# A change to a kernel

A Trainium2 kernel in Tile. Each change is traced through the code before it is run; then its result is given, and at the end why.

## The kernel

This version passes the check below. Parts that the changes do not touch are left out, as marked.

~~~python
from contextlib import ExitStack
from itertools import chain
import concourse.bass as bass
import concourse.tile as tile
from concourse import mybir
from concourse._compat import with_exitstack
from concourse.masks import make_identity
F32 = mybir.dt.float32
I32 = mybir.dt.int32
AF = mybir.ActivationFunctionType
ALU = mybir.AluOpType
AX = mybir.AxisListType
PSUM = bass.MemoryType.PSUM
DRAM = bass.MemoryType.DRAM
P = 128
GROUPS = 32
GN_EPS = 1e-5
CH = 1024
MM = 512
HALF = P // 2
PAD = 2
Z_LOW, Z_HIGH = 1e-25, 1e25
PRODUCT, HOP, SLOT, PACE, ENDPACE, AHEAD = 0.86, 1.7, 0.7, 3.2, 1.5, 4
BQ, BK, BX, BP, CONVB, BD, DSKIP, MAINB, CONVW, ALOG = 0, 1, 2, 3, 4, 5, 6, 7, 8, 12
# ... lines 25 to 41 left out
):
    nc = tc.nc
    B, C, H, W = x.shape
    L = H * W
    NCH = L // CH
    NST = vecs.shape[1] - ALOG
    KC = 4
    SG, NI = 32, P // 32
    NTAP = xhat.shape[1]
    HP, WP = H + 2 * PAD, W + 2 * PAD
    NJT = L // P
    NM = L // MM
    TPM = MM // P
    RPM = MM // W
    scale = float(C) ** -0.5
    xf = x.rearrange("b c h w -> b c (h w)")
    of = out.rearrange("b c h w -> b c (h w)")
    const = ctx.enter_context(tc.tile_pool(name="const", bufs=1))
    small = ctx.enter_context(tc.tile_pool(name="small", bufs=2))
    dram = ctx.enter_context(tc.tile_pool(name="dram", bufs=2, space=DRAM))
    ps = ctx.enter_context(tc.tile_pool(name="ps", bufs=1, space=PSUM))
    pools, ready = {}, set()
    zparts = dram.tile([4, B * NM, MM], F32, tag="zparts", bufs=1, name="zparts")
    def bank(tag, name):
        return pools.get(tag, ps).tile([P, MM], F32, tag=tag, name=name)
    vec = const.tile([P, ALOG + NST], F32, name="vec")
    nc.scalar.dma_start(vec, vecs)
    wv = const.tile([P, C], F32, name="wv")
    nc.scalar.dma_start(wv, mats[:, 2, :])
    setup = ExitStack()
    early = setup.enter_context(tc.tile_pool(name="early", bufs=1))
    wm = early.tile([P, 4, C], F32, name="wm")
    nc.scalar.dma_start(wm, mats[:, :4, :])
    wback = const.tile([P, 2, C], F32, name="wback")
# ... lines 76 to 78 left out
    m3 = const.tile([P, main_w.shape[1], C], F32, name="m3")
    nc.scalar.dma_start(m3, main_w)
    ident = const.tile([P, P], F32, name="ident")
    make_identity(nc, ident)
    ones = const.tile([P, P], F32, name="ones")
    nc.gpsimd.memset(ones, 1.0)
    mhalf = const.tile([P, 1], F32, name="mhalf")
    nc.gpsimd.memset(mhalf, -0.5)
    gcols = const.tile([P, 2, 32], F32, name="gcols")
    nc.gpsimd.memset(gcols, 0.0)
    gsz = C // GROUPS
    def col(i):
        return vec[:, i : i + 1]
    ssm_sb = early.tile([P, 3, HALF], F32, name="ssm_sb")
    nc.scalar.dma_start(ssm_sb, ssm)
    bdiag = const.tile([P, 3, C], F32, name="bdiag")
# ... lines 95 to 98 left out
    NK, NQ = P // SG, NST // NI
    a_neg = const.tile([P, NK * NQ], F32, name="a_neg")
    with tc.tile_pool(name="rates", bufs=1) as tmp:
        every = tmp.tile([P, NK, NQ, NI], F32, name="every")
# ... lines 103 to 108 left out
        mine = tmp.tile([P, NI], F32, name="mine")
# ... lines 110 to 118 left out
    sel = const.tile([P, SG], F32, name="sel")
# ... lines 120 to 122 left out
    skip = const.tile([P, P], F32, name="skip")
    nc.vector.tensor_scalar(skip, ident, col(DSKIP), None, ALU.mult)
    wqk = const.tile([P, C], F32, name="wqk")
    bqk = const.tile([P, 1], F32, name="bqk")
    bv_c = const.tile([P, 1], F32, name="bv_c")
    nc.scalar.dma_start(bv_c, bv.rearrange("o c -> c o"))
    with tc.tile_pool(name="qk", bufs=1) as tmp:
        wt = tmp.tile([P, 2, C], F32, name="wt")
        for m in range(2):
            pw = bank("sa"[m], f"pw{m}")[:, :C]
            nc.tensor.transpose(pw, wm[:, m, :], ident)
            nc.vector.tensor_copy(wt[:, m, :], pw)
        pw = bank("z", "pwqk")
        nc.tensor.matmul(pw[:, :C], wt[:, 0, :], wt[:, 1, :], start=True, stop=True)
        nc.vector.tensor_scalar(wqk, pw[:, :C], scale, None, ALU.mult)
        pw = bank("s", "pbqk")
        nc.tensor.matmul(pw[:, 0:1], wt[:, 1, :], col(BQ), start=True, stop=True)
        nc.vector.tensor_scalar(bqk, pw[:, 0:1], scale, None, ALU.mult)
    zsel = const.tile([P, 1], F32, name="zsel")
    nc.vector.tensor_reduce(zsel, ident[:, 0:P:32], AX.X, ALU.add)
    wtap = const.tile([P, KC, C], F32, name="wtap")
    edge = const.tile([P, KC - 1], F32, name="edge")
    cbias = small.tile([P, 1], F32, tag="cbias", bufs=1, name="cbias")
    for k in range(KC):
        ptap = bank("saz"[k % 3], f"ptap{k}")[:, :C]
        nc.tensor.matmul(
            ptap, col(CONVW + k).to_broadcast([P, P]), ident, start=True, stop=True
        )
        nc.vector.tensor_tensor(wtap[:, k, :], wm[:, 3, :], ptap, ALU.mult)
    for t in range(KC - 1):
        nc.vector.tensor_reduce(
# ... lines 154 to 159 left out
    hbias = const.tile([P, 1], F32, name="hbias")
    nc.vector.tensor_scalar(hbias, cbias, 0.5, None, ALU.mult)
    cw = const.tile([P, NTAP, C], F32, name="cw")
    def build_conv_weights(tmp):
        xx_sb = tmp.tile([P, NTAP, C], F32, name="xx_sb")
        nc.sync.dma_start(xx_sb, xhat)
        id_sb = tmp.tile([P, C], F32, name="id_sb")
        nc.sync.dma_start(id_sb, identity)
        picked = tmp.tile([P, 2, NTAP, C // 2], F32, name="picked")
        for n, (which, table, inds) in enumerate((("xx", wxx, indsxx), ("id", wid, indsid))):
            nr, oc = table.shape[1], table.shape[2]
            acc = picked[:, n]
            one = cw.rearrange("p k c -> p (k c)")[:, : NTAP * oc]
            one = one.rearrange("p (k o) -> p k o", o=oc)
            tab = tmp.tile([P, nr, oc], F32, name=f"tab{which}")
            nc.sync.dma_start(tab, table)
            ii = tmp.tile([P, NTAP], I32, name=f"ii{which}")
            nc.sync.dma_start(ii, inds.to_broadcast([P, NTAP]))
            fi = tmp.tile([P, NTAP], F32, name=f"fi{which}")
            nc.vector.tensor_copy(fi, ii)
            ng = tmp.tile([P, NTAP], F32, name=f"ng{which}")
            nc.vector.tensor_scalar(ng, fi, 0.0, float(nr), ALU.is_lt, ALU.mult)
            nc.vector.tensor_tensor(fi, fi, ng, ALU.add)
            nc.vector.tensor_scalar(fi, fi, 0.0, float(nr - 1), ALU.max, ALU.min)
            for r in range(nr):
                hit = tmp.tile([P, NTAP], F32, name=f"hit{which}{r}")
                nc.vector.tensor_scalar(hit, fi, float(r), None, ALU.is_equal)
                hit_b = hit.unsqueeze(2).to_broadcast([P, NTAP, oc])
                tab_b = tab[:, r : r + 1, :].to_broadcast([P, NTAP, oc])
                if r == 0:
                    nc.vector.tensor_tensor(acc, tab_b, hit_b, ALU.mult)
                else:
                    nc.vector.tensor_tensor(one, tab_b, hit_b, ALU.mult)
                    nc.vector.tensor_tensor(acc, acc, one, ALU.add)
                yield HOP
        for t in range(2):
            def every(ap):
                return ap.rearrange("p k (o t) -> p k o t", t=2)[:, :, :, t]
            idb = id_sb.rearrange("p (o t) -> p o t", t=2)[:, :, t].unsqueeze(1)
            idb = idb.to_broadcast([P, NTAP, C // 2])
            nc.vector.tensor_tensor(every(xx_sb), every(xx_sb), picked[:, 0], ALU.mult)
            nc.vector.tensor_tensor(every(cw), picked[:, 1], idb, ALU.mult)
            yield HOP
        nc.vector.tensor_tensor(cw, cw, xx_sb, ALU.add)
    ASIZE, VSIZE = (H + 4) * (W + 4), (H + 2) * (W + 2)
    NRING = 8
    gn_work = const.tile([P, 2, 2 * 32], F32, name="gn_work")
    gn_sums = const.tile([P, 2, 32 // gsz], F32, name="gn_sums")
    def stats_tile(name):
        return small.tile([P, NM, 6], F32, tag=f"gn_st{name[0]}", name=f"st_{name}")
    def group_norm(st, name):
        def tile(tag, *shape):
            return small.tile([P, *shape], F32, tag=f"gn_{tag}", name=f"{tag}_{name}")
        nc.vector.bn_aggr(gcols[:, :, 0], st.rearrange("p a b -> p (a b)"))
        turned, after = gn_work[:, 0], gn_work[:, 1]
        nc.vector.transpose(turned, gcols.rearrange("p a b -> p (a b)"))
        means, vars_ = (
            turned[:, r * 32 : (r + 1) * 32].rearrange("p (g s) -> p g s", s=gsz) for r in range(2)
        )
        var, mean = (
            after[:, r * 32 : (r + 1) * 32].rearrange("p (g s) -> p g s", s=gsz) for r in range(2)
        )
        total = gn_sums[:, 0]
        nc.vector.tensor_reduce(total, means, AX.X, ALU.add)
        wide = total.unsqueeze(2).to_broadcast([P, 32 // gsz, gsz])
        nc.vector.tensor_scalar(mean, wide, -1.0 / gsz, None, ALU.mult)
        nc.vector.tensor_tensor(means, means, mean, ALU.add)
        nc.vector.tensor_tensor(means, means, means, ALU.mult)
        nc.vector.tensor_tensor(means, means, vars_, ALU.add)
        total = gn_sums[:, 1]
        nc.vector.tensor_reduce(total, means, AX.X, ALU.add)
        wide = total.unsqueeze(2).to_broadcast([P, 32 // gsz, gsz])
        nc.vector.tensor_scalar(var, wide, 1.0 / gsz, GN_EPS, ALU.mult, ALU.add)
        back = tile("back", 2, 32)
        nc.vector.transpose(back.rearrange("p a b -> p (a b)"), after)
        rs, nb = tile("rs", 1), tile("nb", 1)
        nc.gpsimd.tensor_tensor(rs, back[:, 0, 0:1], mhalf, ALU.pow)
        nc.gpsimd.tensor_tensor(nb, back[:, 1, 0:1], rs, ALU.mult)
        yield HOP
        return rs, nb
    def normalise(dst, src, gn):
        nc.scalar.activation(dst, src, AF.Identity, scale=gn[0], bias=gn[1])
    def attention_start(b, xs):
        st = stats_tile(f"a{b}")
        for i in range(NM):
            nc.vector.bn_stats(st[:, i, :], xs[:, bass.ts(i, MM)])
            yield 0.0
        return (yield from group_norm(st, f"a{b}"))
    def attention(b, xs, gn, st, safe):
        xn = pools["big"].tile([P, ASIZE], F32, tag="A", name=f"xn0_{b}")[:, :L]
        v = pools["big"].tile([P, VSIZE], F32, tag="V", name=f"v_{b}")
        v = v[:, : NJT * C].rearrange("p (j c) -> p j c", c=C)
        pvs = {}
        def piece(i):
            cut = bass.ts(i, L // 4)
            normalise(xn[:, cut], xs[:, cut], gn)
        def keys(i):
            pvs[i] = bank("saz"[i % 3], f"pv_{b}_{i}").rearrange("p (t c) -> p t c", c=C)
            for t in range(TPM):
                nc.tensor.matmul(
                    pvs[i][:, t, :], xn[:, bass.ts(i * TPM + t, P)], wv, start=True, stop=True
                )
        piece(0)
        yield HOP / 2
        for i in range(NM):
            if i % 2 == 0 and i // 2 + 1 < 4:
                piece(i // 2 + 1)
            keys(i)
            yield 2.4
            if i > 0:
                nc.scalar.copy(v[:, (i - 1) * TPM : i * TPM, :], pvs.pop(i - 1))
        nc.scalar.copy(v[:, (NM - 1) * TPM :, :], pvs.pop(NM - 1))
        ring = pools["big"].tile([P, NRING, MM], F32, tag="xt", name=f"pt_{b}")
        later = {}
        rq, acc, zp, mb = {}, {}, {}, {}
        N = NM * NJT
        def after(u, n, f, *args):
            later.setdefault(u + n, []).append((f, args))
        def queries(blk):
            pr = bank("s", f"pr_{b}_{blk}")
            nc.tensor.matmul(pr, wqk, xn[:, bass.ts(blk, MM)], start=True, stop=True)
            rq[blk] = pools["bg"].tile([P, MM], F32, tag="r", name=f"r_{b}_{blk}")
            nc.scalar.activation(rq[blk], pr, AF.Identity, bias=bqk)
        def row_max(blk):
            part = small.tile([P, TPM, NM], F32, tag="part", name=f"part_{b}_{blk}")
# ... lines 285 to 292 left out
            m = small.tile([P, TPM], F32, tag="rmax", name=f"rmax_{b}_{blk}")
# ... lines 294 to 296 left out
            mb[blk] = pools["bg"].tile([P, MM], F32, tag="w", bufs=4, name=f"mb_{b}_{blk}")
            nc.scalar.copy(mb[blk], pb)
        def spread(dst, cols):
            for t in range(TPM):
                nc.tensor.matmul(
                    dst[:, bass.ts(t, P)], cols[:, t : t + 1].to_broadcast([P, P]), ident,
                    start=True, stop=True,
                )
        def scores(u):
            blk, j = divmod(u, NJT)
            sc = bank(("s", "s2")[u % 2], f"sc_{b}_{u}")
            nc.tensor.matmul(sc, xn[:, bass.ts(j, P)], rq[blk], start=True, stop=True)
            pt = ring[:, u % NRING, :]
            if safe:
                nc.vector.tensor_tensor(pt, sc, mb[blk], ALU.subtract)
                nc.scalar.activation(pt, pt, AF.Exp)
            else:
                nc.scalar.activation(pt, sc, AF.Exp)
        def values(u):
            blk, j = divmod(u, NJT)
            if j == 0:
                acc[blk] = bank("a", f"acc_{b}_{blk}")
            nc.tensor.matmul(
                acc[blk], v[:, j, :], ring[:, u % NRING, :], start=j == 0, stop=j == NJT - 1
            )
        def sums(u):
            blk, j = divmod(u, NJT)
            if j == 3:
                zp[blk] = bank("z", f"zp_{b}_{blk}")
            for g in range(4):
                nc.tensor.matmul(
                    zp[blk][g * 32 : (g + 1) * 32, :], ones[:, :32],
                    ring[:, (u - 3 + g) % NRING, :], start=j == 3, stop=j == NJT - 1,
                    tile_position=(0, g * 32), skip_group_check=True,
                )
        state = {}
        def evict(blk):
            zs = pools["bg"].tile([P, MM], F32, tag="zs", bufs=1, name=f"zs_{b}_{blk}")
            nc.scalar.copy(zs, zp.pop(blk))
            raw = pools["bg"].tile([P, MM], F32, tag="raw", bufs=1, name=f"raw_{b}_{blk}")
            nc.scalar.copy(raw, acc.pop(blk))
            nc.sync.dma_start(zparts[:, b * NM + blk, :], zs[0:P:32, :])
            state[blk] = raw, zs
        def turn(blk):
            raw, zs = state[blk]
            pb = bank("z", f"pzb_{b}_{blk}")
            nc.tensor.matmul(pb, zsel.to_broadcast([P, P]), zs, start=True, stop=True)
            state[blk] = raw, pb
        def settle(blk):
            raw, pb = state.pop(blk)
            cut = bass.ts(blk, MM)
            nc.vector.reciprocal(pb, pb)
            nc.vector.tensor_tensor(pb, raw, pb, ALU.mult)
            nc.vector.scalar_tensor_tensor(xs[:, cut], pb, bv_c, xs[:, cut], ALU.add, ALU.add)
            nc.vector.bn_stats(st[:, blk, :], xs[:, cut])
        queries(0)
        yield HOP
        for u in range(N + 2):
            blk, j = divmod(u, NJT)
            cost = 0.0
            if u < N:
                if safe and j == 0:
                    row_max(blk)
                scores(u)
                cost += PRODUCT
            w = u - 2
            if 0 <= w < N:
                values(w)
                cost += PRODUCT
                d = w % NJT
                if d == 3:
                    after(u, 2, sums, w)
                elif d % 4 == 3:
                    sums(w)
                    cost += PRODUCT
                if d == NJT - 1:
                    evict(blk - 1)
                    if blk < NM:
                        after(u, 1, turn, blk - 1)
                        after(u, 3, settle, blk - 1)
                    else:
                        turn(blk - 1)
                        yield PRODUCT
                        settle(blk - 1)
                        break
            if j == 17 and blk + 1 < NM:
                queries(blk + 1)
                cost += PRODUCT
            for f, args in later.pop(u, ()):
                f(*args)
                cost += PRODUCT
            yield cost or HOP
    def conv(b, xs, tag, st, weights, k, finish, name, residual=False):
        pad = k // 2
        hp, wp = H + 2 * pad, W + 2 * pad
        size = {"A": ASIZE, "V": VSIZE}[tag]
        xp = pools["big"].tile([P, size], F32, tag=tag, name=f"xp{name}_{b}")
        xp = xp[:, : hp * wp].rearrange("p (h w) -> p h w", w=wp)
        nc.gpsimd.memset(xp[:, :pad, :], 0.0)
        nc.gpsimd.memset(xp[:, hp - pad :, :], 0.0)
        nc.gpsimd.memset(xp[:, pad : hp - pad, :pad], 0.0)
        nc.gpsimd.memset(xp[:, pad : hp - pad, wp - pad :], 0.0)
        gn = yield from group_norm(st, f"{name}{b}")
        xh = xs.rearrange("p (h w) -> p h w", w=W)
        def piece(i):
            h0, h1 = i * H // 4, (i + 1) * H // 4
            normalise(xp[:, pad + h0 : pad + h1, pad : pad + W], xh[:, h0:h1, :], gn)
        piece(0)
        yield HOP / 2
        piece(1)
        done = None
        for i in range(NM):
            if i < 2:
                piece(2 + i)
            acc = bank("saz"[i % 3], f"pc{name}_{b}_{i}")
            for t in range(k * k):
                dy, dx = divmod(t, k)
                y = i * RPM + dy
                nc.tensor.matmul(
                    acc.rearrange("p (r w) -> p r w", w=W), weights[:, t, :],
                    xp[:, y : y + RPM, dx : dx + W],
                    start=t == 0, stop=t == k * k - 1 and not residual,
                )
                if t == 2 and done is not None:
                    finish(*done)
                if t % 3 == 2:
                    yield 3 * PRODUCT
            if residual:
                nc.tensor.matmul(acc, ident, xs[:, bass.ts(i, MM)], start=False, stop=True)
            yield PRODUCT
            done = i, acc
        yield HOP
        finish(*done)
    def scan_prep(b, xs, st, mats4):
        bc, dd, dxd, xcd, xsd = mats4
        pad = KC - 1
        xn = pools["big"].tile([P, VSIZE], F32, tag="V", name=f"xn2_{b}")
        nc.gpsimd.memset(xn[:, :pad], 0.0)
        nc.gpsimd.memset(xn[:, pad + L : 2 * pad + L], 0.0)
        gn = yield from group_norm(st, f"s{b}")
        def piece(i):
            cut = slice(i * L // 4, (i + 1) * L // 4)
            normalise(xn[:, pad + cut.start : pad + cut.stop], xs[:, cut], gn)
            nc.sync.dma_start(xsd[:, cut], xs[:, cut])
        piece(0)
        piece(3)
        yield HOP
        return scan_operands(b, xn, mats4, piece)
    def scan_operands(b, xn, mats4, piece):
        bc, dd, dxd, xcd, xsd = mats4
        pad = KC - 1
        HM = NM // 2
        xc = pools["big"].tile([P, ASIZE], F32, tag="A", name=f"xc_{b}")[:, :L]
        delta = pools["big"].tile([P, L], F32, tag="xt", name=f"delta_{b}")
        pts, ths, pzs, pbs, us, late = {}, {}, {}, {}, {}, {}
        def taps(i, *ks):
            if ks[0] == 0:
                pts[i] = bank("s", f"pt_{b}_{i}")
            pt = pts[i]
            t = i * MM
            for k in ks:
                lo = L + 2 * pad - 1 - k - t - (MM - 1)
                views = (xn[:, t + k : t + k + MM], xn[:, lo : lo + MM][:, ::-1])
                for d, view in enumerate(views):
                    r = slice(d * HALF, (d + 1) * HALF)
                    nc.tensor.matmul(
                        pt[r, :], wtap[:, k, r], view,
                        start=k == 0, stop=k == KC - 1,
                        tile_position=(0, d * HALF), skip_group_check=True,
                    )
                    if i == 0 and k == 0:
                        nc.tensor.matmul(
                            pt[r, : pad], ident[:, r], edge, start=False, stop=False,
                            tile_position=(0, d * HALF), skip_group_check=True,
                        )
        def halves(i):
            pt = pts.pop(i)
            nc.scalar.activation(xc[:, bass.ts(i, MM)], pt, AF.Identity, scale=0.5, bias=hbias)
            ths[i] = pools["bg"].tile([P, MM], F32, tag="w", bufs=4, name=f"th_{b}_{i}")
            nc.scalar.activation(ths[i], pt, AF.Tanh, scale=0.5, bias=hbias)
        def silu(i):
            cut = bass.ts(i, MM)
            nc.vector.scalar_tensor_tensor(
                xc[:, cut], ths.pop(i), 1.0, xc[:, cut], ALU.add, ALU.mult
            )
            if i % 2:
                c = i // 2
                nc.sync.dma_start(xcd[c], xc[:, bass.ts(c, CH)])
        def product(i, m, tag):
            pb = bank(tag, f"pb{m}_{b}_{i}")
            nc.tensor.matmul(pb, bdiag[:, m, :], xc[:, bass.ts(i, MM)], start=True, stop=True)
            return pb
        def row(i, m):
            bs = pools["bg"].tile([P, MM], F32, tag="w", bufs=4, name=f"bs{m}_{b}_{i}")
            nc.scalar.copy(bs, pbs.pop((i, m)))
            c, h = divmod(i, CH // MM)
            nc.sync.dma_start(bc[m - 1][c][:, bass.ts(h, MM)], bs)
        def softplus(i):
            pz = pzs[i]
            nc.scalar.activation(delta[:, bass.ts(i, MM)], pz, AF.Relu, bias=col(BD))
            nc.scalar.activation(pz, pz, AF.Abs, bias=col(BD))
        def digits(i):
            cut = bass.ts(i, MM)
            pz, u = pzs.pop(i), us[i]
            nc.vector.scalar_tensor_tensor(pz, u, 1.0, pz, ALU.subtract, ALU.subtract)
            nc.vector.tensor_tensor(delta[:, cut], delta[:, cut], pz, ALU.subtract)
        def join(c):
            for i in range(c * CH // MM, (c + 1) * CH // MM):
                cut = bass.ts(i, MM)
                nc.vector.tensor_tensor(delta[:, cut], delta[:, cut], us.pop(i), ALU.add)
            nc.sync.dma_start(dd[c], delta[:, bass.ts(c, CH)])
        def drives(c):
            if c == NCH // 2:
                late["dx"] = pools["big"].tile([P, VSIZE], F32, tag="V", name=f"dx_{b}")
            cut = bass.ts(c, CH)
            dx = late.get("dx", xc)[:, cut]
            nc.gpsimd.tensor_tensor(dx, delta[:, cut], xc[:, cut], ALU.mult)
            nc.sync.dma_start(dxd[c], dx)
        def delta_product(i):
            pzs[i] = product(i, 0, ("z", "s2")[i % 2])
        def row_product(i, m):
            pbs[i, m] = product(i, m, "a")
        def exp(i):
            nc.scalar.activation(pzs[i], pzs[i], AF.Exp, scale=-1.0)
            tag = ("r", "r", "raw", "zs")[i % 4]
            us[i] = pools["bg"].tile(
                [P, MM], F32, tag=tag, bufs=2 if tag == "r" else 1, name=f"u1_{b}_{i}"
            )
            nc.scalar.activation(us[i], pzs[i], AF.Identity, bias=ones[:, 0:1])
        def logs(i):
            for n in range(i, i + HM):
                nc.scalar.activation(us[n], us[n], AF.Ln)
        slots = {}
        def at(slot, f, *args):
            slots.setdefault(slot, []).append((f, args))
        EVERY = 5
        for i in range(NM):
# ... lines 534 to 544 left out
            at(t + 13, digits, i)
            at(t + 13, row, i, 2)
        for i in (0, HM):
            t = EVERY * (i + HM - 1) + 15
            at(t, logs, i)
            for n, c in enumerate(range(i * MM // CH, (i + HM) * MM // CH)):
                at(t + 1 + n, join, c)
                at(t + 3 + n, drives, c)
            at(t + 3 + HM * MM // CH, ready.add, (b, i + HM))
        at(1, piece, 1)
        at(2, piece, 2)
        for t in range(max(slots) + 1):
            for f, args in slots.get(t, ()):
                f(*args)
            yield SLOT
        ready.add((b, "all"))
    KG = NK // 2
    TICKS = NCH * 2 * NQ * KG
    def scan_core(mats4, ynds, before, widen, result):
        ticks = [
            (b, c, d, q, g) for b in range(B)
            for c in range(NCH) for d in range(2) for q in range(NQ) for g in range(KG)
        ]
        rows, rep, dbs, hcs, hold, yacc, xcs, last = {}, {}, {}, {}, {}, {}, {}, {}
        das = {}
        def to_pool(i):
            return i % 5 in (1, 3) if ticks[i][0] + 1 < B else i % 3 == 2
        def at(i):
            b, c, d, q, g = ticks[i]
            n = (d * KG + g) * NQ + q
            return slice(n, n + 1)
        def load(i):
            b, c, d, q, g = ticks[i]
            (bmat, cmat), dd, dxd, xcd, _ = mats4[b]
            if q == 0:
                for name, src in (("de", dd), ("dx", dxd)):
                    t = pools["rep"].tile([P, CH], F32, tag=name, name=f"{name}_{b}_{c}_{d}_{g}")
                    k = d * KG + g
                    src = src[c, k * SG : (k + 1) * SG].unsqueeze(1)
                    nc.sync.dma_start(t, src.to_broadcast([SG, NI, CH]))
                    rep[name, b, c, d, g] = t
            if g == 0:
                for name, src in (("b", bmat), ("c", cmat)):
                    t = pools["rows"].tile([P, CH], F32, tag=name, name=f"{name}r_{b}_{c}_{d}_{q}")
                    n = d * NST + q * NI
                    nc.sync.dma_start(t, src[c, n : n + NI].unsqueeze(0).to_broadcast([SG, NI, CH]))
                    rows[name, b, c, d, q] = t
            if d == 0 and q == NQ - 2 and g == 0:
                xcs[b, c] = pools["rows"].tile([P, CH], F32, tag="xc", bufs=1, name=f"xcr_{b}_{c}")
                nc.sync.dma_start(xcs[b, c], xcd[c])
        def decay(i, h):
# ... lines 596 to 602 left out
            da = pool.tile([P, size], F32, tag="da", bufs=2 if size == CH else 3, name=f"da_{i}_{h}")
# ... lines 604 to 607 left out
        def drive(i):
            b, c, d, q, g = ticks[i]
            dbs[i] = pools["rows"].tile([P, CH], F32, tag="db", name=f"db_{i}")
            nc.gpsimd.tensor_tensor(dbs[i], rep["dx", b, c, d, g], rows["b", b, c, d, q], ALU.mult)
        def recur(i):
            b, c, d, q, g = ticks[i]
            hc = pools["hc"].tile([P, CH], F32, tag="hc", name=f"hc_{i}")
# ... lines 615 to 626 left out
        def keep(i):
            b, c, d, q, g = ticks[i]
            if i not in hold:
                return
            end = hold.pop(i)
            if b not in last:
                last[b] = small.tile([P, NK * NQ], F32, tag="last", name=f"last_{b}")
            if c + 1 < NCH:
                nc.scalar.copy(last[b][:, at(i)], end)
        def weigh(i):
            b, c, d, q, g = ticks[i]
            if to_pool(i):
                nc.gpsimd.tensor_tensor(hcs[i], hcs[i], rows["c", b, c, d, q], ALU.mult)
        def collect(i):
# ... lines 641 to 672 left out
            ys = pools["bg"].tile([P, MM], F32, tag="ys", name=f"ys_{b}_{c}_{d}")
# ... lines 674 to 677 left out
        def do(step, i, *args):
            if 0 <= i < n:
                step(i, *args)
        for i in range(-AHEAD, n + 4):
# ... lines 682 to 699 left out
            yield i
    def scan_end(b, xs, st, yt, pieces):
        for i in pieces:
            cut = bass.ts(i, MM)
            po = bank("saz"[i % 3], f"po_{b}_{i}")
            nc.tensor.matmul(po, ident, xs[:, cut], start=True, stop=False)
            nc.tensor.matmul(po, wback[:, i % 2, :], yt[:, cut], start=False, stop=True)
            yield 2 * PRODUCT
            nc.scalar.activation(xs[:, cut], po, AF.Identity, bias=col(BP))
            yield PRODUCT
            nc.vector.bn_stats(st[:, i, :], xs[:, cut])
    def program(safe):
        mats4, ynds, xss, ends = {}, {}, {}, {}
        ready.clear()
        def start(b, after=0):
            for _ in range(after):
                yield 0.0
            xss[b] = pools["big"].tile([P, L], F32, tag="xf", name=f"x_{b}")
            for c in range(NCH):
                nc.sync.dma_start(xss[b][:, bass.ts(c, CH)], xf[b][:, bass.ts(c, CH)])
                yield 0.0
            for _ in range(after):
                yield 0.0
            return (yield from attention_start(b, xss[b]))
        def front(b, gn):
            xs = xss[b]
            st = stats_tile(f"e{b}")
            yield from attention(b, xs, gn, st, safe)
            st2 = stats_tile(f"s{b}")
            def add(i, acc):
                cut = bass.ts(i, MM)
                nc.vector.tensor_tensor(xs[:, cut], acc, xs[:, cut], ALU.add)
                nc.vector.bn_stats(st2[:, i, :], xs[:, cut])
            yield from conv(b, xs, "A", st, cw, 5, add, "e")
            def mat(name):
                return dram.tile([NCH, P, CH], F32, tag=name, name=f"{name}_{b}")
            mats4[b] = (
                [mat("bm"), mat("cm")], mat("dd"), mat("dxd"), mat("xcd"),
                dram.tile([P, L], F32, tag="xsd", bufs=B, name=f"xsd_{b}"),
            )
            ynds[b] = dram.tile([NM, P, MM], F32, tag="ynd", bufs=B, name=f"ynd_{b}")
            operands = yield from scan_prep(b, xs, st2, mats4[b])
            if b + 1 < B:
                return (yield from both(operands, start(b + 1, 10)))
            yield from operands
        def stage(b, pieces, done):
            if b not in ends:
                xs = pools["big"].tile([P, L], F32, tag=("xt", "xf")[b % 2], name=f"xt_{b}")
                yt = pools["big"].tile([P, ASIZE], F32, tag="A", name=f"yt_{b}")
                ends[b] = xs, stats_tile(f"m{b}"), yt
                for c in range(NCH):
                    nc.sync.dma_start(xs[:, bass.ts(c, CH)], mats4[b][4][:, bass.ts(c, CH)])
                    yield HOP
            while (b, done) not in ready:
                yield HOP
            for i in pieces:
                r = slice(0, P) if done != "lower" else slice(i % 2 * HALF, (i % 2 + 1) * HALF)
                nc.sync.dma_start(ends[b][2][r, bass.ts(i, MM)], ynds[b][i][r, :])
                yield HOP
        def end(b, pieces):
            xs, st, yt = ends[b]
            yield from scan_end(b, xs, st, yt, pieces)
        def back(b):
            xs, st, _ = ends[b]
            def put(i, acc):
                cut = bass.ts(i, MM)
                if b + 1 < B:
                    to = pools["bg"].tile([P, MM], F32, tag="w", bufs=4, name=f"o_{b}_{i}")
                    nc.scalar.activation(to, acc, AF.Identity, bias=col(MAINB))
                else:
                    to = xs[:, cut]
                    nc.vector.scalar_tensor_tensor(to, acc, col(MAINB), to, ALU.add, ALU.add)
                nc.sync.dma_start(of[b][:, cut], to)
            yield from conv(b, xs, "V", st, m3, 3, put, "m", residual=b + 1 < B)
        def both(*gens):
            gens, last = list(gens), None
            while gens:
                for g in list(gens):
                    try:
                        yield next(g)
                    except StopIteration as stop:
                        gens.remove(g)
                        last = stop.value if stop.value is not None else last
            return last
        PER = CH // MM
        inner, last = range(PER, NM - PER), range(NM - PER, NM)
        def images(gn):
            for b in range(B):
                gn = yield from front(b, gn)
            for a in range(B - 1):
                yield from stage(a, range(NM), "scan")
                yield from end(a, range(NM))
                yield from back(a)
            for pieces, done in ((inner, "inner"), (last, "last")):
                yield from stage(B - 1, pieces, done)
                yield from end(B - 1, pieces)
            yield from stage(B - 1, range(PER), "lower")
            ready.add((B - 1, "staged"))
        with ExitStack() as es, tc.manual_schedule():
            pools["big"] = es.enter_context(tc.tile_pool(name=f"big{safe}", bufs=1))
            pools["bg"] = es.enter_context(tc.tile_pool(name=f"bg{safe}", bufs=2))
            banks = ExitStack()
            pools["s2"] = banks.enter_context(tc.tile_pool(name=f"narrow{safe}", bufs=1, space=PSUM))
            pools.pop("wide", None)
            def widen():
                def swap():
                    banks.close()
                    pools["wide"] = es.enter_context(
                        tc.tile_pool(name=f"wide{safe}", bufs=1, space=PSUM)
                    )
                    del pools["s2"]
                return swap if (B - 1, "all") in ready else None
            first = start(0)
            while True:
                try:
                    next(first)
                except StopIteration as stop:
                    work = images(stop.value)
                    break
            if not safe:
                with tc.tile_pool(name="tables", bufs=1) as tmp:
                    for _ in build_conv_weights(tmp):
                        next(work)
            pools["rep"] = es.enter_context(tc.tile_pool(name=f"rep{safe}", bufs=3))
            pools["rows"] = es.enter_context(tc.tile_pool(name=f"rows{safe}", bufs=3))
            pools["hc"] = es.enter_context(tc.tile_pool(name=f"hc{safe}", bufs=6))
            pace = PACE
            def before(b):
                nonlocal pace
                while (b, NM // 2) not in ready:
                    next(work)
                if b + 1 == B:
                    pace = ENDPACE
            def result():
                while (B - 1, "staged") not in ready:
                    next(work)
                return ends[B - 1][2]
            credit = 0.0
            for i in scan_core(mats4, ynds, before, widen, result):
                if i % TICKS == 6 and i > TICKS:
                    ready.add((i // TICKS - 1, "scan"))
                if i == B * TICKS - TICKS // NCH + 6:
                    ready.update({(B - 1, "inner"), (B - 1, "lower")})
                if i == B * TICKS - TICKS // NCH // 2 + 6:
                    ready.add((B - 1, "last"))
                credit = min(credit + pace / 2, pace)
                while credit > 0:
                    credit -= next(work, pace)
            for _ in work:
                pass
            for _ in chain(end(B - 1, range(PER)), back(B - 1)):
                pass
    program(False)
    NZ = B * NM * TPM
    with tc.tile_pool(name="fit", bufs=1) as tmp:
        zt = tmp.tile([NZ, 4, P], F32, name="zt")
        for g in range(4):
            nc.sync.dma_start(zt[:, g, :], zparts[g].rearrange("k (h q) -> (k h) q", q=P))
        z = tmp.tile([NZ, P], F32, name="z")
        nc.vector.tensor_reduce(z, zt.rearrange("k g q -> k q g"), AX.X, ALU.add)
        fit = tmp.tile([NZ, P], F32, name="fit")
        nc.vector.tensor_scalar(fit, z, Z_LOW, None, ALU.is_ge)
        nc.vector.tensor_scalar(z, z, Z_HIGH, None, ALU.is_le)
        nc.vector.tensor_tensor(fit, fit, z, ALU.mult)
        fits = tmp.tile([NZ, 1], F32, name="fits")
        nc.vector.tensor_reduce(fits, fit, AX.X, ALU.add)
        out_of_range = small.tile([P, 1], I32, tag="oor", bufs=1, name="out_of_range")
        pf = bank("s", "pfit")
        nc.tensor.matmul(pf[:, 0:1], ones[:NZ, :], fits, start=True, stop=True)
        nc.vector.tensor_scalar(
            out_of_range, pf[:, 0:1], -1.0, float(B * L), ALU.mult, ALU.add
        )
    again = nc.values_load(out_of_range[0:1, 0:1], min_val=0, max_val=B * L)
    with tc.If(again > 0):
        program(True)
def _arrays(i):
    import numpy as np
    l0, l1, l2, l3 = ("L0_conv_", "L1_conv_", "L2_conv_", "L3_conv_")
    def both(name):
        return np.concatenate([np.asarray(i[f"{l2}f_{name}"]), np.asarray(i[f"{l2}r_{name}"])])
    def c_of(a):
        return np.asarray(a).reshape(P, -1)
    mats = [i[l0 + "Wq"], i[l0 + "Wk"], i[l0 + "Wv"], i[l2 + "Wx"], i[l2 + "Wp"]]
    vecs = [i[l0 + "bq"], i[l0 + "bk"], i[l2 + "bx"], i[l2 + "bp"], both("conv_b"), both("bd")]
    vecs += [both("D"), i[l3 + "main_b"], both("conv_w"), both("Alog")]
    def radial(a):
        return np.repeat(np.asarray(a).transpose(1, 2, 0), 2, axis=0)
    def taps(a):
        a = np.asarray(a)
        return a.transpose(1, 2, 3, 0).reshape(a.shape[1], -1, a.shape[0])
# ... lines 890 to 904 left out
def kernel(**inputs):
# ... lines 906 to 910 left out
    args = [
        nc.dram_tensor(k, v.shape, mybir.dt.from_np(v.dtype), kind="ExternalInput").ap()
# ... lines 913 to 915 left out
    args.append(nc.dram_tensor("out_0_dram", shape, F32, kind="ExternalOutput").ap())
# ... lines 917 to 921 left out
~~~

## The check

Each version is built for the chip and then run in the instruction-level simulator with its race detector on. The run must end, and the outputs must be finite and agree with the reference within bounds. A version can fail by a data race, a semaphore race, a deadlock, NaN or inf, wrong values, a read of memory that it has not written, or a refusal by the build. The simulator fills memory that was never written with NaN and refuses most reads of bytes that still belong to an earlier tile. Tile gives a tile its slot at its first write; tiles of one tag take their slots in the order in which the code first writes them, while other ready work may be reordered; a deadlock over slots is found when the kernel is built.

## Change 1, to the kernel above

~~~diff
--- before.py
+++ after.py
@@ -61,7 +61,6 @@
     dram = ctx.enter_context(tc.tile_pool(name="dram", bufs=2, space=DRAM))
     ps = ctx.enter_context(tc.tile_pool(name="ps", bufs=1, space=PSUM))
     pools, ready = {}, set()
-    zparts = dram.tile([4, B * NM, MM], F32, tag="zparts", bufs=1, name="zparts")
     def bank(tag, name):
         return pools.get(tag, ps).tile([P, MM], F32, tag=tag, name=name)
     vec = const.tile([P, ALOG + NST], F32, name="vec")
@@ -138,6 +137,7 @@
         pw = bank("s", "pbqk")
         nc.tensor.matmul(pw[:, 0:1], wt[:, 1, :], col(BQ), start=True, stop=True)
         nc.vector.tensor_scalar(bqk, pw[:, 0:1], scale, None, ALU.mult)
+    zall = const.tile([P, B * NJT], F32, name="zall")
     zsel = const.tile([P, 1], F32, name="zsel")
     nc.vector.tensor_reduce(zsel, ident[:, 0:P:32], AX.X, ALU.add)
     wtap = const.tile([P, KC, C], F32, name="wtap")
@@ -202,6 +202,8 @@
             yield HOP
         nc.vector.tensor_tensor(cw, cw, xx_sb, ALU.add)
     ASIZE, VSIZE = (H + 4) * (W + 4), (H + 2) * (W + 2)
+    def large(n, name):
+        return pools["big"].tile([P, ASIZE], F32, tag=f"A{n % 2}", name=name)
     NRING = 8
     gn_work = const.tile([P, 2, 2 * 32], F32, name="gn_work")
     gn_sums = const.tile([P, 2, 32 // gsz], F32, name="gn_sums")
@@ -239,36 +241,45 @@
         return rs, nb
     def normalise(dst, src, gn):
         nc.scalar.activation(dst, src, AF.Identity, scale=gn[0], bias=gn[1])
-    def attention_start(b, xs):
+    def attention_start(b, xn):
         st = stats_tile(f"a{b}")
         for i in range(NM):
-            nc.vector.bn_stats(st[:, i, :], xs[:, bass.ts(i, MM)])
+            nc.vector.bn_stats(st[:, i, :], xn[:, bass.ts(i, MM)])
             yield 0.0
-        return (yield from group_norm(st, f"a{b}"))
-    def attention(b, xs, gn, st, safe):
-        xn = pools["big"].tile([P, ASIZE], F32, tag="A", name=f"xn0_{b}")[:, :L]
+        gn = yield from group_norm(st, f"a{b}")
+        while b > 0 and (b - 1, "taps") not in ready:
+            yield 0.0
         v = pools["big"].tile([P, VSIZE], F32, tag="V", name=f"v_{b}")
         v = v[:, : NJT * C].rearrange("p (j c) -> p j c", c=C)
         pvs = {}
         def piece(i):
             cut = bass.ts(i, L // 4)
-            normalise(xn[:, cut], xs[:, cut], gn)
+            normalise(xn[:, cut], xn[:, cut], gn)
         def keys(i):
-            pvs[i] = bank("saz"[i % 3], f"pv_{b}_{i}").rearrange("p (t c) -> p t c", c=C)
+            tag = "s" if b > 0 else "saz"[i % 3]
+            pvs[i] = bank(tag, f"pv_{b}_{i}").rearrange("p (t c) -> p t c", c=C)
             for t in range(TPM):
                 nc.tensor.matmul(
                     pvs[i][:, t, :], xn[:, bass.ts(i * TPM + t, P)], wv, start=True, stop=True
                 )
+        def take(i):
+            nc.scalar.copy(v[:, i * TPM : (i + 1) * TPM, :], pvs.pop(i))
         piece(0)
-        yield HOP / 2
+        yield SLOT
         for i in range(NM):
             if i % 2 == 0 and i // 2 + 1 < 4:
                 piece(i // 2 + 1)
             keys(i)
-            yield 2.4
-            if i > 0:
-                nc.scalar.copy(v[:, (i - 1) * TPM : i * TPM, :], pvs.pop(i - 1))
-        nc.scalar.copy(v[:, (NM - 1) * TPM :, :], pvs.pop(NM - 1))
+            yield SLOT
+            if b > 0:
+                take(i)
+                yield 0.0
+            elif i > 0:
+                take(i - 1)
+        if b == 0:
+            take(NM - 1)
+        return xn, v
+    def attention(b, xs, xn, v, st, safe):
         ring = pools["big"].tile([P, NRING, MM], F32, tag="xt", name=f"pt_{b}")
         later = {}
         rq, acc, zp, mb = {}, {}, {}, {}
@@ -330,26 +341,52 @@
                     tile_position=(0, g * 32), skip_group_check=True,
                 )
         state = {}
+        fill = pools.get("fill") if not safe else None
+        sides = {}
+        def side_sums(u):
+            blk, j = divmod(u, NJT)
+            eng, e = (nc.vector, nc.gpsimd)[j % 2], "dp"[j % 2]
+            if j < 2:
+                sides[blk, e] = fill.tile([P, MM], F32, tag=f"side{e}", name=f"side{e}_{blk}")
+                eng.tensor_copy(sides[blk, e], ring[:, u % NRING, :])
+            else:
+                s = sides[blk, e]
+                eng.tensor_tensor(s, s, ring[:, u % NRING, :], ALU.add)
         def evict(blk):
-            zs = pools["bg"].tile([P, MM], F32, tag="zs", bufs=1, name=f"zs_{b}_{blk}")
-            nc.scalar.copy(zs, zp.pop(blk))
+            zs = None
+            if not fill:
+                zs = pools["bg"].tile([P, MM], F32, tag="zs", bufs=1, name=f"zs_{b}_{blk}")
+                nc.scalar.copy(zs, zp.pop(blk))
             raw = pools["bg"].tile([P, MM], F32, tag="raw", bufs=1, name=f"raw_{b}_{blk}")
             nc.scalar.copy(raw, acc.pop(blk))
-            nc.sync.dma_start(zparts[:, b * NM + blk, :], zs[0:P:32, :])
             state[blk] = raw, zs
         def turn(blk):
             raw, zs = state[blk]
+            parts = [(zs, zsel)] if zs is not None else [
+                (sides.pop((blk, e)), ones[:, 0:1]) for e in "dp"
+            ]
+            pz = bank("z", f"pz_{b}_{blk}")
+            for t in range(TPM):
+                for n, (part, add) in enumerate(parts):
+                    nc.tensor.matmul(
+                        pz[:, t : t + 1], part[:, bass.ts(t, P)], add,
+                        start=n == 0, stop=n == len(parts) - 1,
+                    )
+            z = zall[:, b * NJT + blk * TPM : b * NJT + (blk + 1) * TPM]
+            nc.vector.tensor_copy(z, pz[:, :TPM])
+            zr = small.tile([P, TPM], F32, tag="zr", name=f"zr_{b}_{blk}")
+            nc.vector.reciprocal(zr, z)
+            state[blk] = raw, zr
+        def settle(blk):
+            raw, zr = state.pop(blk)
             pb = bank("z", f"pzb_{b}_{blk}")
-            nc.tensor.matmul(pb, zsel.to_broadcast([P, P]), zs, start=True, stop=True)
-            state[blk] = raw, pb
-        def settle(blk):
-            raw, pb = state.pop(blk)
+            spread(pb, zr)
             cut = bass.ts(blk, MM)
-            nc.vector.reciprocal(pb, pb)
             nc.vector.tensor_tensor(pb, raw, pb, ALU.mult)
             nc.vector.scalar_tensor_tensor(xs[:, cut], pb, bv_c, xs[:, cut], ALU.add, ALU.add)
             nc.vector.bn_stats(st[:, blk, :], xs[:, cut])
         queries(0)
+        ready.add((b, "begun"))
         yield HOP
         for u in range(N + 2):
             blk, j = divmod(u, NJT)
@@ -364,7 +401,9 @@
                 values(w)
                 cost += PRODUCT
                 d = w % NJT
-                if d == 3:
+                if fill:
+                    side_sums(w)
+                elif d == 3:
                     after(u, 2, sums, w)
                 elif d % 4 == 3:
                     sums(w)
@@ -378,6 +417,7 @@
                         turn(blk - 1)
                         yield PRODUCT
                         settle(blk - 1)
+                        ready.add((b, "attended"))
                         break
             if j == 17 and blk + 1 < NM:
                 queries(blk + 1)
@@ -389,7 +429,7 @@
     def conv(b, xs, tag, st, weights, k, finish, name, residual=False):
         pad = k // 2
         hp, wp = H + 2 * pad, W + 2 * pad
-        size = {"A": ASIZE, "V": VSIZE}[tag]
+        size = VSIZE if tag == "V" else ASIZE
         xp = pools["big"].tile([P, size], F32, tag=tag, name=f"xp{name}_{b}")
         xp = xp[:, : hp * wp].rearrange("p (h w) -> p h w", w=wp)
         nc.gpsimd.memset(xp[:, :pad, :], 0.0)
@@ -446,9 +486,9 @@
         bc, dd, dxd, xcd, xsd = mats4
         pad = KC - 1
         HM = NM // 2
-        xc = pools["big"].tile([P, ASIZE], F32, tag="A", name=f"xc_{b}")[:, :L]
+        xc = large(b, f"xc_{b}")[:, :L]
         delta = pools["big"].tile([P, L], F32, tag="xt", name=f"delta_{b}")
-        pts, ths, pzs, pbs, us, late = {}, {}, {}, {}, {}, {}
+        pts, ths, pzs, pbs, us = {}, {}, {}, {}, {}
         def taps(i, *ks):
             if ks[0] == 0:
                 pts[i] = bank("s", f"pt_{b}_{i}")
@@ -506,12 +546,9 @@
                 nc.vector.tensor_tensor(delta[:, cut], delta[:, cut], us.pop(i), ALU.add)
             nc.sync.dma_start(dd[c], delta[:, bass.ts(c, CH)])
         def drives(c):
-            if c == NCH // 2:
-                late["dx"] = pools["big"].tile([P, VSIZE], F32, tag="V", name=f"dx_{b}")
             cut = bass.ts(c, CH)
-            dx = late.get("dx", xc)[:, cut]
-            nc.gpsimd.tensor_tensor(dx, delta[:, cut], xc[:, cut], ALU.mult)
-            nc.sync.dma_start(dxd[c], dx)
+            nc.gpsimd.tensor_tensor(xc[:, cut], delta[:, cut], xc[:, cut], ALU.mult)
+            nc.sync.dma_start(dxd[c], xc[:, cut])
         def delta_product(i):
             pzs[i] = product(i, 0, ("z", "s2")[i % 2])
         def row_product(i, m):
@@ -553,6 +590,8 @@
             at(t + 3 + HM * MM // CH, ready.add, (b, i + HM))
         at(1, piece, 1)
         at(2, piece, 2)
+        at(2, ready.add, (b, "read"))
+        at(EVERY * (NM - 1) + 4, ready.add, (b, "taps"))
         for t in range(max(slots) + 1):
             for f, args in slots.get(t, ()):
                 f(*args)
@@ -709,28 +748,33 @@
             yield PRODUCT
             nc.vector.bn_stats(st[:, i, :], xs[:, cut])
     def program(safe):
-        mats4, ynds, xss, ends = {}, {}, {}, {}
+        mats4, ynds, ends = {}, {}, {}
         ready.clear()
+        def load(tile, b):
+            for c in range(NCH):
+                nc.sync.dma_start(tile[:, bass.ts(c, CH)], xf[b][:, bass.ts(c, CH)])
+                yield 0.0
         def start(b, after=0):
-            for _ in range(after):
-                yield 0.0
-            xss[b] = pools["big"].tile([P, L], F32, tag="xf", name=f"x_{b}")
-            for c in range(NCH):
-                nc.sync.dma_start(xss[b][:, bass.ts(c, CH)], xf[b][:, bass.ts(c, CH)])
+            while b > 0 and (b - 1, "read") not in ready:
                 yield 0.0
             for _ in range(after):
                 yield 0.0
-            return (yield from attention_start(b, xss[b]))
-        def front(b, gn):
-            xs = xss[b]
+            xn = large(b, f"x_{b}")[:, :L]
+            yield from load(xn, b)
+            for _ in range(after):
+                yield 0.0
+            return (yield from attention_start(b, xn))
+        def front(b, xn, v):
+            xs = large(b + 1, f"xs_{b}")[:, :L]
+            yield from load(xs, b)
             st = stats_tile(f"e{b}")
-            yield from attention(b, xs, gn, st, safe)
+            yield from attention(b, xs, xn, v, st, safe)
             st2 = stats_tile(f"s{b}")
             def add(i, acc):
                 cut = bass.ts(i, MM)
                 nc.vector.tensor_tensor(xs[:, cut], acc, xs[:, cut], ALU.add)
                 nc.vector.bn_stats(st2[:, i, :], xs[:, cut])
-            yield from conv(b, xs, "A", st, cw, 5, add, "e")
+            yield from conv(b, xs, f"A{b % 2}", st, cw, 5, add, "e")
             def mat(name):
                 return dram.tile([NCH, P, CH], F32, tag=name, name=f"{name}_{b}")
             mats4[b] = (
@@ -744,8 +788,8 @@
             yield from operands
         def stage(b, pieces, done):
             if b not in ends:
-                xs = pools["big"].tile([P, L], F32, tag=("xt", "xf")[b % 2], name=f"xt_{b}")
-                yt = pools["big"].tile([P, ASIZE], F32, tag="A", name=f"yt_{b}")
+                xs = pools["big"].tile([P, L], F32, tag=("xt", "A0")[b % 2], name=f"xt_{b}")
+                yt = large(1, f"yt_{b}")
                 ends[b] = xs, stats_tile(f"m{b}"), yt
                 for c in range(NCH):
                     nc.sync.dma_start(xs[:, bass.ts(c, CH)], mats4[b][4][:, bass.ts(c, CH)])
@@ -783,9 +827,10 @@
             return last
         PER = CH // MM
         inner, last = range(PER, NM - PER), range(NM - PER, NM)
-        def images(gn):
+        def images():
+            begun = yield from start(0)
             for b in range(B):
-                gn = yield from front(b, gn)
+                begun = yield from front(b, *begun)
             for a in range(B - 1):
                 yield from stage(a, range(NM), "scan")
                 yield from end(a, range(NM))
@@ -809,17 +854,17 @@
                     )
                     del pools["s2"]
                 return swap if (B - 1, "all") in ready else None
-            first = start(0)
-            while True:
-                try:
-                    next(first)
-                except StopIteration as stop:
-                    work = images(stop.value)
-                    break
+            work = images()
             if not safe:
-                with tc.tile_pool(name="tables", bufs=1) as tmp:
-                    for _ in build_conv_weights(tmp):
+                with tc.tile_pool(name="fill", bufs=2) as pools["fill"]:
+                    while not (0, "begun") in ready:
                         next(work)
+                    with tc.tile_pool(name="tables", bufs=1) as tmp:
+                        for _ in build_conv_weights(tmp):
+                            next(work)
+                    while (0, "attended") not in ready:
+                        next(work)
+                del pools["fill"]
             pools["rep"] = es.enter_context(tc.tile_pool(name=f"rep{safe}", bufs=3))
             pools["rows"] = es.enter_context(tc.tile_pool(name=f"rows{safe}", bufs=3))
             pools["hc"] = es.enter_context(tc.tile_pool(name=f"hc{safe}", bufs=6))
@@ -850,25 +895,16 @@
             for _ in chain(end(B - 1, range(PER)), back(B - 1)):
                 pass
     program(False)
-    NZ = B * NM * TPM
-    with tc.tile_pool(name="fit", bufs=1) as tmp:
-        zt = tmp.tile([NZ, 4, P], F32, name="zt")
-        for g in range(4):
-            nc.sync.dma_start(zt[:, g, :], zparts[g].rearrange("k (h q) -> (k h) q", q=P))
-        z = tmp.tile([NZ, P], F32, name="z")
-        nc.vector.tensor_reduce(z, zt.rearrange("k g q -> k q g"), AX.X, ALU.add)
-        fit = tmp.tile([NZ, P], F32, name="fit")
-        nc.vector.tensor_scalar(fit, z, Z_LOW, None, ALU.is_ge)
-        nc.vector.tensor_scalar(z, z, Z_HIGH, None, ALU.is_le)
-        nc.vector.tensor_tensor(fit, fit, z, ALU.mult)
-        fits = tmp.tile([NZ, 1], F32, name="fits")
-        nc.vector.tensor_reduce(fits, fit, AX.X, ALU.add)
-        out_of_range = small.tile([P, 1], I32, tag="oor", bufs=1, name="out_of_range")
-        pf = bank("s", "pfit")
-        nc.tensor.matmul(pf[:, 0:1], ones[:NZ, :], fits, start=True, stop=True)
-        nc.vector.tensor_scalar(
-            out_of_range, pf[:, 0:1], -1.0, float(B * L), ALU.mult, ALU.add
-        )
+    fit = small.tile([P, B * NJT], F32, tag="fit", bufs=1, name="fit")
+    nc.vector.tensor_scalar(fit, zall, Z_LOW, None, ALU.is_ge)
+    nc.vector.tensor_scalar(zall, zall, Z_HIGH, None, ALU.is_le)
+    nc.vector.tensor_tensor(fit, fit, zall, ALU.mult)
+    fits = small.tile([P, 1], F32, tag="fits", bufs=1, name="fits")
+    nc.vector.tensor_reduce(fits, fit, AX.X, ALU.add)
+    out_of_range = small.tile([P, 1], I32, tag="oor", bufs=1, name="out_of_range")
+    pf = bank("s", "pfit")
+    nc.tensor.matmul(pf[:, 0:1], ones, fits, start=True, stop=True)
+    nc.vector.tensor_scalar(out_of_range, pf[:, 0:1], -1.0, float(B * L), ALU.mult, ALU.add)
     again = nc.values_load(out_of_range[0:1, 0:1], min_val=0, max_val=B * L)
     with tc.If(again > 0):
         program(True)
~~~

### Trace

1. Hunks in order.
   - `zparts` (DRAM) goes. `zall` [P, B*NJT] enters `const`. `large` picks tag `A0` or `A1`.
   - `attention_start` normalises in place, allocates `v` (tag `V`) and runs keys. Image 1 uses bank `s` only.
   - `side_sums` adds ring slots into tags `sided` and `sidep` of pool `fill`.
   - `evict`, `turn` and `settle` use `pz` and `pzb` (both bank `z`), `zall` and `zr`.
   - Flags `begun`, `attended`, `read` and `taps` are added.
   - `conv` takes `A0`/`A1`. `xc` uses `large(b)`. `drives` always works in place.
   - `program` gains `load`, a second copy of x, a new `stage` tag and the `fill` scope.
   - The fit test reads `zall`.

2. Sizes. The sizes taken are H=W=64, B=4: L=4096, NJT=32, NM=8, TPM=4, NCH=4, ASIZE=4624, VSIZE=4356. These are inferred; the shape lines are not printed.

3. Who holds `A0` and `A1`?
   - Image 0: `x_0` is `large(0)`=A0 and `xs_0` is `large(1)`=A1. `conv` takes `A0` after the last `scores` and `queries` read xn. `xc_0` takes A0 after that conv.
   - Image 1: `x_1` takes A1, so `xs_0` must be finished. Its last readers are `piece(1)` and `piece(2)` at slots 1 and 2. `at(2, ready.add, (b, "read"))` is appended after `at(2, piece, 2)`, and `start` waits for it.
   - `xs_1` is `large(2)`=A0, traced only once `both` has exhausted operands, so every access of `xc_0` is traced.
   - Conv 1 takes A1, where xn of image 1 is dead; `xc_1` takes A1 next. `yt_0` takes A1, `xt_0` takes `xt`, `xt_1` takes A0 (`xs_1` was copied to `xsd`), and `yt_1` takes A1 after `end(0)`.
   - No tile is touched after its successor's first write.

4. Does in-place normalisation lose the residual? `piece` overwrites xn after `bn_stats` has read all eight cuts. `settle` adds into `xs`, which `yield from load(xs, b)` fills separately from `xf[b]`. The residual is raw x, as before.

5. Tag `V` and bank `s` for image 1. Lines 534 to 544, which place `taps` and `halves`, are left out. Could `v_1` or `pv_1_0` be written while `xn2_0` or `pt_0_7` still has readers to be traced?
   - `taps(i+1, 0)` opens the next `pt` in single-buffered bank `s`. If the pattern repeats every five slots, `halves(i)` comes no later than when tile i+1 begins, so for i=7 within five slots.
   - The flag is set at 5*7+4=39. `both` runs operands first: start then traces `piece(0)` and yields; slot 40 runs; only then does `keys(0)` write bank `s`. `take(0)`, the first write of `v`, comes later still.
   - Given that repetition, no reader is left behind. `take(i)` follows each `keys(i)` before the next one opens `s`. `product` uses `z`, `s2` and `a`.
   - Whether `collect` also uses `s` is unseen. `pt` was already held in `s` across yields, so this hold is no new kind.

6. `drives` in place for c=2,3. It runs from slot 5*7+15+3=53. The last printed consumer, `row(i, 2)` for i=7, is at 35+13=48, and its product precedes it. `silu` sent `xcd` from the same cut earlier; a later write to the same tile is a WAR that Tile tracks. Chunk c touches only its own cut, so the removal of `dx` is sound.

7. `side_sums`, run by hand for block 0.
   - w=0: Vector copies slot 0 into `sided`. w=1: GpSimd copies slot 1 into `sidep`. w=2: Vector adds slot 2. w=31: GpSimd adds slot 7. Each tile collects 16 of 32 key tiles.
   - Ring slot w%8 is rewritten at u=w+8, after these reads at u=w+2 in program order.
   - The first write of each side tile is a copy over all 512 columns, so nothing unwritten is read. Operands are all in SBUF, legal for GpSimd, and each core works its own partitions throughout.
   - Two buffers cover w=32 beginning before `turn(0)` at u=34.

8. `turn`. Four columns, each `part[:, t*128:...]` as lhsT [128,128] and [128,1] as rhs: row q of column t is the sum for query 128t+q.
   - With sides, both contribute with `ones`. Otherwise `zs` meets `zsel`, which is 1 at partitions 0, 32, 64 and 96, one row per quadrant sum.
   - Does `start` on column 1 hurt column 0? The Trainium skill's PSUM page says `first_mm` clears bits over the bank, not data. Each column's group is complete before the next begins, so the sums stay.

9. `settle`. `spread(pb, zr)` gives `pb[m, 128t+q] = zr[q, t]`, the reciprocal in the column order of `raw`. The multiply has one PSUM input, and so does the next instruction. `spread` is defined earlier in the same function.

10. Bank `z` in the `zs` path of image 1: evict at u=33 copies `zp` out, `pz` opens at 34, `pzb` at 36, and the next `zp` at 37+2=39. The last block runs sums at d=31 before evict, then turn and settle. No overlap.

11. `fill` scope. `fill = pools.get("fill")` is evaluated when attention(0) starts, inside the `with`. `attended` is added after the last settle, so every side tile is used before the exit. Image 1 and the safe run find no key and take the `zs` path. `tables` closes inside `fill`; `cw` is finished in a few dozen yields against 258 attention steps, if the hidden tables are small.

12. Generators. `both` returns start's `(xn, v)`, since operands return None. `front` passes it, `*begun` unpacks it, and the last `front` returns None unused. Waiting yields of 0.0 cannot spin: `both` alternates with operands, which set the flags.

13. SBUF in bytes, taking NST=64 and 32-byte padding.
    - const: 26,816 with `zall`. small: about 3,680. bg: 4096+8192+2048+2048+4096=20,480.
    - big: 2*18,496+17,440+16,384=70,816, which is 2,112 more than before.
    - rep, rows, hc: 24,576+40,960+24,576=90,112.
    - Total 211,904 against about 208 KiB (about 212,800), leaving about 900, provided `early` (2,816) is closed in an unseen line and `da` lives in PSUM. The old total leaves no room for `da` in SBUF, which supports the latter. `setup` has no purpose but to be closed, and `wm` is last read in the tap loop.
    - During attention(0), 121,792+8,192 plus tables is far smaller. It fits, narrowly.

14. Fit. `zall` has 128 columns, index b*32+blk*4+t, all written by `tensor_copy`. `fits` sums 128 columns and `ones` sums 128 partitions: 16384 = B*L, so `again` is 0 for in-range sums. `zr` is computed before `zall` is overwritten.

15. Weighing. Nothing found is wrong on the printed lines. The riskiest new access is image 1's `v` and bank `s` being claimed while image 0's operands still run; the `taps` flag and the extra yield before `keys(0)` close it, subject to hidden slots. Next comes the narrow space margin, a build refusal if an assumption fails. The forecast is a pass.

Verdict before the run: it passes the check (chance of passing: 77 in 100).

### Result

The version passed the check. It also gave the right result on a Trainium2 chip.

## Why change 1 passed

A near version deadlocked:

~~~text
DeadlockException: Deadlock detected!
Tile pv_1_0_2422 (needed by I-2423, InstMatmult from kernel.py::262) is waiting for a slot of tag 's' of pool 'ps' (bufs=1); all of that tag's slots are held by pt_0_7_2394.
If the tiles on a line above must be live at the same time, raise bufs= for their tag or give some of them another tag.
  line 953, in kernel: with tile.TileContext(nc) as tc:
~~~

From that version to this one:

~~~diff
--- before.py
+++ after.py
@@ -592,5 +592,5 @@
         at(2, piece, 2)
         at(2, ready.add, (b, "read"))
-        at(EVERY * (NM - 1) + 1, ready.add, (b, "taps"))
+        at(EVERY * (NM - 1) + 4, ready.add, (b, "taps"))
         for t in range(max(slots) + 1):
             for f, args in slots.get(t, ()):
~~~

The tightest place is bank `s`, one buffer in pool `ps`, shared by image 0's `pt` tiles and image 1's `pv` tiles. Image 1's generator runs interleaved with image 0's through `both(operands, start(b + 1, 10))`. It may claim `s` only after `while b > 0 and (b - 1, "taps") not in ready`.

The flag is set by `at(EVERY * (NM - 1) + 4, ready.add, (b, "taps"))`, slot 39 with `NM` = 8. After it, start traces `piece(0)` and yields. Slot 40 of the operands is then traced, and only then `keys(0)`.

In the near version the flag comes at slot 36. By the printed yields, start reaches its wait at about slot 35, so `keys(0)` follows slot 37. The message names the pair: `pv_1_0_2422`, needed by I-2423, waits for `s`, and `pt_0_7_2394` holds it. The last use of that `pt` tile, likely a read in `halves(7)`, was thus still untraced after slot 37, and the pass puts it no later than slot 40. The line that places it is left out.

The deciding rule comes from the message, the stated slot rule and `tc.manual_schedule()`: with `bufs=1` and each engine's order fixed as written, a tile must not be first written before its predecessor's last access is traced if that access then stands behind work that needs the new tile. For image 1, `take(i)` is traced one yield after `keys(i)` and before `keys(i + 1)`, which keeps the same rule among the `pv` tiles.

The trace in hindsight. The forecast was right. Step 5 decided it: flag at slot 39, `keys(0)` after slot 40, bank `s` single-buffered. The recounts agree: 16 of 32 key tiles per side tile in step 7, and the pz, pzb and zp times 34, 36 and 39 in step 10. Step 5 rested on left-out lines, assuming that the five-slot pattern repeats. Step 13 guessed that `early` is closed and that `da` lies in PSUM, and step 11 that the tables are small. The pass settles that the slots and the space suffice, though not each guess by itself. The near message confirms the danger that step 5 chose.

To carry over. When a second generator is interleaved and shares a single-buffered tag, count the slot at which its first write is traced against the slot of the old tile's last read, including the yields between the flag and that write.
